# Replacing the zero-valued semaphore waits in the attention and epilogue stages with initial credits and skipped waits

A Trainium2 kernel in raw Bass, reviewed for correctness before it was run.

## The reference

~~~python
import numpy as np
import jax
import jax.numpy as jnp
def _softmax(x, axis=-1):
    return jax.nn.softmax(x, axis=axis)
def _gelu(x):
    return jax.nn.gelu(x, approximate=True)
def _silu(x):
    return jax.nn.silu(x)
def _sigmoid(x):
    return jax.nn.sigmoid(x)
def _layernorm(x, axis=-1, eps=1e-05):
    m = jnp.mean(x, axis=axis, keepdims=True)
    v = jnp.var(x, axis=axis, keepdims=True)
    return (x - m) / jnp.sqrt(v + eps)
def _scatter_add(tgt, idx, src, axis=0):
    return tgt.at[idx].add(src)
def _segment_sum(src, seg, n):
    return jax.ops.segment_sum(src, seg, n)
kernel_name = 'mk_adj_preln_d1_adj_r2_5029d9'
def setup_inputs(seed: int=0):
    np.random.seed(seed)
    _w = jnp.asarray
    def _rec_inputs():
        import jax
        import jax.numpy as jnp
        _gk = jax.random.key(seed)
        x = -0.0005207 + 1.001 * jax.random.normal(jax.random.fold_in(_gk, 1), (2048, 256), jnp.float32)
        _w = (1.0 + jnp.arange(2048, dtype=jnp.float32)) ** (-0.5)
        _w = _w / _w.mean()
        _pij = jnp.clip(0.00390625 * _w[:, None] * _w[None, :], 0.0, 1.0)
        _a = jax.random.uniform(jax.random.fold_in(_gk, 2), (2048, 2048)) < _pij
        adj = _a.astype(jnp.int32)
        _nm = jnp.ones((2048,), dtype=bool)
        nodemask = jnp.where(_nm, 1.0, 0.0).astype(jnp.int32)
        return (x, adj, nodemask)
    x, adj, nodemask = _rec_inputs()
    def _L0_gnn_setup():
        import jax, jax.numpy as jnp
        import numpy as np
        D = 256
        H = 8
        HD = D // H
        EPS = 1e-05
        NEG = -1e+30
        def layer_norm(x, scale, bias):
            mu = jnp.mean(x, axis=-1, keepdims=True)
            var = jnp.mean(jnp.square(x - mu), axis=-1, keepdims=True)
            return (x - mu) * jax.lax.rsqrt(var + EPS) * scale + bias
        key = jax.random.key(seed)
        ks = jax.random.split(key, 16)
        S = T = 2048
        inp = {'h_source': jax.random.normal(ks[0], (S, D), jnp.float32), 'h_target': jax.random.normal(ks[1], (T, D), jnp.float32), 'edge_mask': jax.random.randint(ks[2], (T, S), 0, 2, jnp.int32), 'source_mask': jnp.ones((S,), jnp.int32), 'target_mask': jnp.ones((T,), jnp.int32), 'ln1_scale': jnp.ones((D,), jnp.float32), 'ln1_bias': jnp.zeros((D,), jnp.float32), 'Wq': jax.random.normal(ks[3], (D, D), jnp.float32) / np.sqrt(D), 'bq': jnp.zeros((D,), jnp.float32), 'Wk': jax.random.normal(ks[4], (D, D), jnp.float32) / np.sqrt(D), 'bk': jnp.zeros((D,), jnp.float32), 'Wv': jax.random.normal(ks[5], (D, D), jnp.float32) / np.sqrt(D), 'bv': jnp.zeros((D,), jnp.float32), 'Wo': jax.random.normal(ks[6], (D, D), jnp.float32) / np.sqrt(D), 'bo': jnp.zeros((D,), jnp.float32), 'ln2_scale': jnp.ones((D,), jnp.float32), 'ln2_bias': jnp.zeros((D,), jnp.float32), 'W1': jax.random.normal(ks[7], (D, 4 * D), jnp.float32) / np.sqrt(D), 'W2': jax.random.normal(ks[8], (4 * D, D), jnp.float32) / np.sqrt(4 * D)}
        return inp
    _L0_gnn_all = _L0_gnn_setup()
    _L0_gnn_in = {k: v for k, v in _L0_gnn_all.items() if k in ('h_target', 'ln1_scale', 'ln1_bias', 'Wq', 'bq', 'Wk', 'bk', 'Wv', 'bv', 'Wo', 'bo', 'ln2_scale', 'ln2_bias', 'W1', 'W2')}
    del _L0_gnn_all
    return {'x': x, 'adj': adj, 'nodemask': nodemask, 'L0_gnn_h_target': _L0_gnn_in['h_target'], 'L0_gnn_ln1_scale': _L0_gnn_in['ln1_scale'], 'L0_gnn_ln1_bias': _L0_gnn_in['ln1_bias'], 'L0_gnn_Wq': _L0_gnn_in['Wq'], 'L0_gnn_bq': _L0_gnn_in['bq'], 'L0_gnn_Wk': _L0_gnn_in['Wk'], 'L0_gnn_bk': _L0_gnn_in['bk'], 'L0_gnn_Wv': _L0_gnn_in['Wv'], 'L0_gnn_bv': _L0_gnn_in['bv'], 'L0_gnn_Wo': _L0_gnn_in['Wo'], 'L0_gnn_bo': _L0_gnn_in['bo'], 'L0_gnn_ln2_scale': _L0_gnn_in['ln2_scale'], 'L0_gnn_ln2_bias': _L0_gnn_in['ln2_bias'], 'L0_gnn_W1': _L0_gnn_in['W1'], 'L0_gnn_W2': _L0_gnn_in['W2']}
def reference(x, adj, nodemask, L0_gnn_h_target, L0_gnn_ln1_scale, L0_gnn_ln1_bias, L0_gnn_Wq, L0_gnn_bq, L0_gnn_Wk, L0_gnn_bk, L0_gnn_Wv, L0_gnn_bv, L0_gnn_Wo, L0_gnn_bo, L0_gnn_ln2_scale, L0_gnn_ln2_bias, L0_gnn_W1, L0_gnn_W2):
    import jax
    import jax.numpy as jnp
    def _L0_gnn_ref(h_source, h_target, edge_mask, source_mask, target_mask, ln1_scale, ln1_bias, Wq, bq, Wk, bk, Wv, bv, Wo, bo, ln2_scale, ln2_bias, W1, W2):
        import jax, jax.numpy as jnp
        import numpy as np
        D = 256
        H = 8
        HD = D // H
        EPS = 1e-05
        NEG = -1e+30
        def layer_norm(x, scale, bias):
            mu = jnp.mean(x, axis=-1, keepdims=True)
            var = jnp.mean(jnp.square(x - mu), axis=-1, keepdims=True)
            return (x - mu) * jax.lax.rsqrt(var + EPS) * scale + bias
        smask = (source_mask == 1)[:, None]
        tmask = (target_mask == 1)[:, None]
        hs = layer_norm(h_source, ln1_scale, ln1_bias)
        ht = layer_norm(h_target, ln1_scale, ln1_bias)
        hs = jnp.where(smask, hs, 0.0)
        ht = jnp.where(tmask, ht, 0.0)
        T, S = (ht.shape[0], hs.shape[0])
        q = (ht @ Wq + bq).reshape(T, H, HD) / jnp.sqrt(jnp.float32(HD))
        k = (hs @ Wk + bk).reshape(S, H, HD)
        v = (hs @ Wv + bv).reshape(S, H, HD)
        logits = jnp.einsum('thd,shd->hts', q, k)
        logits = jnp.where(edge_mask[None] != 0, logits, NEG)
        probs = jax.nn.softmax(logits, axis=-1)
        ctx = jnp.einsum('hts,shd->thd', probs, v).reshape(T, D)
        attn = ctx @ Wo + bo
        attn = jnp.where(tmask, attn, 0.0)
        ht = ht + attn
        ht = layer_norm(ht, ln2_scale, ln2_bias)
        ht = jnp.where(tmask, ht, 0.0)
        ff = jax.nn.gelu(ht @ W1) @ W2
        return ht + ff
    h = jnp.maximum(_layernorm(x, axis=-1), 0.0)
    x = x + _L0_gnn_ref(h, L0_gnn_h_target, adj, nodemask, nodemask, L0_gnn_ln1_scale, L0_gnn_ln1_bias, L0_gnn_Wq, L0_gnn_bq, L0_gnn_Wk, L0_gnn_bk, L0_gnn_Wv, L0_gnn_bv, L0_gnn_Wo, L0_gnn_bo, L0_gnn_ln2_scale, L0_gnn_ln2_bias, L0_gnn_W1, L0_gnn_W2)
    return x
_drawn_inputs = setup_inputs
def setup_inputs(seed=0):
    import zlib
    import numpy as np
    out = dict(_drawn_inputs(seed))
    spreads = {'L0_gnn_ln1_scale': (1.0, 0.2),
     'L0_gnn_ln1_bias': (0.0, 0.1),
     'L0_gnn_bq': (0.0, 0.415),
     'L0_gnn_bk': (0.0, 0.8),
     'L0_gnn_bv': (0.0, 0.1),
     'L0_gnn_bo': (0.0, 0.1),
     'L0_gnn_ln2_scale': (1.0, 0.2),
     'L0_gnn_ln2_bias': (0.0, 0.1)}
    factors = {}
    for name, (base, spread) in spreads.items():
        noise = np.random.default_rng([zlib.crc32(name.encode()), seed]).standard_normal(out[name].shape)
        drawn = base * np.exp(spread * noise) if base else spread * noise
        out[name] = jnp.asarray(drawn.astype(out[name].dtype))
    for name, factor in factors.items():
        out[name] = (out[name] * factor).astype(out[name].dtype)
    return out
~~~

## The kernel before

This version passed the check below.

Parts that the change does not touch are left out, as marked.

~~~python
from contextlib import ExitStack
import concourse.bass as bass
from concourse import mybir
F32 = mybir.dt.float32
F16 = mybir.dt.float16
BF16 = mybir.dt.bfloat16
I32 = mybir.dt.int32
ALU = mybir.AluOpType
ACT = mybir.ActivationFunctionType
P = 128
N = 2048
D = 256
H = 8
HD = D // H
F = 4 * D
NT = N // P
DC = D // P
FC = F // P
TB = 512
TT = TB // P
NTB = N // TB
UNITS = NTB * H
STEPS = NT
PAIRS = STEPS // 2
AHEAD = 3
SHIFT_ROW = 3 * HD
VW = 2 * HD + 1
VS = VW + 1
CTX_TB = TT * H * VW
BLK32 = TT * N // 2
NEG = -1e30
EPS = 1e-5
INV_SQRT_HD = float(HD) ** -0.5
SHIFT_MAX = 60000.0
CREDIT = 2
CTX0 = 2176
assert CTX0 >= CTX_TB and BLK32 >= CTX_TB and CTX0 % 2 == 0
def bcast_rows(vec):
    return vec.partition_broadcast(P)
def gnn_kernel(nc, x, adj, nodemask, h_target, ln1_scale, ln1_bias, Wq, bq, Wk, bk, Wv, bv, Wo, bo,
               ln2_scale, ln2_bias, W1, W2, out):
    with ExitStack() as top:
        def sb(stack, name, shape, dt):
            return stack.enter_context(nc.sbuf_tensor(name, shape, dt))
        def psum(stack, name, shape, dt=F32):
            return stack.enter_context(nc.psum_tensor(name, shape, dt))
        def sem(name):
            return top.enter_context(nc.semaphore(name))
        mask_ctx = sb(top, "mask_ctx", [P, CTX0 + NTB * BLK32], F32)
        mask_nat = mask_ctx[:, CTX0:].bitcast(BF16).rearrange("p (t s) -> p t s", s=N)
        node_f = sb(top, "node_f", [P, NT], F32)
# ... lines 52 to 64 left out
def prologue(nc, sb, psum, sem, g):
# ... lines 66 to 69 left out
    with ExitStack() as mem:
        src = qT[:, UNITS // 2:, :].bitcast(F32).rearrange("p u t -> p (u t)").rearrange("p (t d) -> p t d", d=D)
        tgt = sb(mem, "tgt", [P, NT, D], F32)
        adj_in = [sb(mem, f"adj_in{i}", [P, N], I32) for i in range(2)]
        wkv = sb(mem, "wkv", [P, DC, 2, D], F32)
        wq = sb(mem, "wq", [P, DC, D], F32)
        spare = g["mask_ctx"]
        bias_kv = spare[:, 0:2 * D].rearrange("p (k d) -> p k d", k=2)
        bias_q = spare[:, 2 * D:3 * D]
        normed = [spare[:, (3 + i) * D:(4 + i) * D] for i in range(2)]
        assert 5 * D <= CTX0
        ln1_g = sb(mem, "ln1_g", [P, DC], F32)
        ln1_b = sb(mem, "ln1_b", [P, DC], F32)
        node_i = sb(mem, "node_i", [P, NT], I32)
        nT = [sb(mem, f"nT{i}", [P, DC, P], F32) for i in range(2)]
        kvf = [sb(mem, f"kvf{i}", [P, 2, D], F32) for i in range(2)]
        stack = [sb(mem, f"stack{i}", [P, H, P], F16) for i in range(2)]
# ... lines 87 to 93 left out
        neg_big = sb(mem, "neg_big", [P, NT], F32)
        tpose = [psum(mem, f"tpose{i}", [P, DC, P]) for i in range(2)]
        proj = [psum(mem, f"proj{i}", [P, 2, D]) for i in range(2)]
        stackT = [psum(mem, f"stackT{i}", [P, H, P], F16) for i in range(2)]
        WEIGHTS = 9 * 16
# ... lines 99 to 116 left out
        with nc.Block() as block:
# ... lines 118 to 136 left out
            @block.gpsimd
            def _(pool):
                for m in (ident32, ident16, identb):
                    nc.gpsimd.memset(m[:, :], 0.0).then_inc(ident_made, 1)
                pool.wait_ge(ident_made, 3)
                for m in (ident32, ident16, identb):
                    nc.gpsimd.affine_select(out=m[:, :], in_=m[:, :], compare_op=ALU.not_equal, fill=1.0, base=0,
                                            pattern=[[-1, P]], channel_multiplier=1).then_inc(ident_made, 1)
                for s in stack:
                    nc.gpsimd.memset(s[:, :, :], 0.0).then_inc(ident_made, 1)
                pool.wait_ge(ident_made, 8)
                for s in stack:
                    nc.gpsimd.memset(s[:, :, SHIFT_ROW:SHIFT_ROW + 1], 1.0).then_inc(ident_made, 1)
                nc.gpsimd.memset(v_sb[:, :, :, 2 * HD:VS], 1.0).then_inc(ident_made, 1)
                with pool.Fori(0, NT // 2) as i:
                    for b in range(2):
                        n = 2 * i + b
                        pool.wait_ge(hi_ready, n + 1)
                        nc.gpsimd.tensor_tensor(v_tile(n)[:, :, HD:2 * HD], heads(kvf[b][:, 1, :]),
                                                v_tile(n)[:, :, 0:HD], ALU.subtract).then_inc(v_lo, 1)
            @block.scalar
            def _(act):
# ... lines 159 to 169 left out
                def features(n, b):
                    act.wait_ge(tp_ready, n + 1 + CREDIT)
                    act.wait_ge(proj_ready, n + 1)
                    for c in range(DC):
                        last = nc.scalar.activation(nT[b][:, c, :], tpose[b][:, c, :], ACT.Identity,
                                                    bias=ln1_b[:, c:c + 1], scale=ln1_g[:, c:c + 1])
                    last.then_inc(nT_ready, 1)
                def high_parts(n, b, kind):
                    act.wait_ge(kv_ready, n + 1 + CREDIT)
                    act.wait_ge(stT_ready, n + 1)
                    kq = heads(kvf[b][:, 0, :]).unsqueeze(2).to_broadcast([P, H, 2, HD])
                    st = stack[b][:, :, :].rearrange("p h (r d) -> p h r d", r=4)
                    if kind == "target":
                        nc.scalar.activation(st[:, :, 0:3:2, :], kq, ACT.Copy).then_inc(hi_ready, 1)
                        return
                    nc.scalar.activation(st[:, :, 0:2, :], kq, ACT.Copy)
                    nc.scalar.activation(v_tile(n)[:, :, 0:HD], heads(kvf[b][:, 1, :]), ACT.Copy).then_inc(hi_ready, 1)
                def degrees(n, b, i):
# ... lines 188 to 206 left out
            def _(dve):
# ... lines 208 to 212 left out
                def spread(tiles, mean, done):
# ... lines 214 to 219 left out
                    link(nc.vector.tensor_tensor(tmp[:, 2, :], me, mo, ALU.add))
                    link(nc.vector.tensor_scalar(mean[:, :], tmp[:, 2, :], 0.5, None, ALU.mult))
                    link(nc.vector.tensor_tensor(tmp[:, 0, :], tmp[:, 0, :], tmp[:, 0, :], ALU.mult))
                    link(nc.vector.scalar_tensor_tensor(out=tmp[:, 1, :], in0=tmp[:, 0, :], scalar=D / 4.0,
                                                        in1=tmp[:, 1, :], op0=ALU.mult, op1=ALU.add))
                    nc.vector.tensor_scalar(tmp[:, 3, :], tmp[:, 1, :], 1.0 / D, EPS, ALU.mult, ALU.add).then_inc(var_ready, 1)
                def normalize(n, b, tiles, m, mean, rstd):
                    dve.wait_ge(tp_ready, n + 1)
                    nc.vector.tensor_scalar(normed[b][:, :], tiles[:, bass.ds(m, 1), :].rearrange("p t d -> p (t d)"),
                                            mean[:, bass.ds(m, 1)], rstd[:, bass.ds(m, 1)],
                                            ALU.subtract, ALU.mult).then_inc(norm_done, 1)
                dve.sem_inc(mask_done, CREDIT)
                dve.wait_ge(src_in, 16)
                spread(src, s_mean, 1)
# ... lines 234 to 237 left out
                dve.wait_ge(wts_in, WEIGHTS)
                link(nc.vector.tensor_scalar(node_f[:, :], node_i[:, :], 1.0, None, ALU.is_equal))
                dve.wait_ge(relu_done, NT)
                spread(src, s_mean, 2)
# ... lines 242 to 247 left out
                def project(n, b, kind):
# ... lines 249 to 263 left out
                    dve.wait_ge(q_raw, m + 1)
                    nc.vector.tensor_scalar(kvf[b][:, 0, :], kvf[b][:, 1, :], q_scale[:, bass.ds(m, 1)], None,
                                            ALU.mult).then_inc(kv_ready, 1)
                def make_mask(n, b):
# ... lines 268 to 313 left out
                def target_tile(blk, t, more):
# ... lines 315 to 319 left out
                    stack_out(n, t % 2, q_place(blk, t))
                with dve.Fori(0, NTB - 1) as blk:
                    for t in range(TT):
                        target_tile(blk, t, True)
                for t in range(TT):
                    target_tile(NTB - 1, t, t < TT - 1)
                dve.wait_ge(stT_done, 2 * NT + CREDIT)
            @block.tensor
            def _(pe):
                for s in (nT_ready, proj_ready, kv_ready, stack_ready, stT_ready, stT_done, v_lo, tp_ready):
                    pe.sem_inc(s, CREDIT)
                pe.wait_ge(ident_made, 11)
                pe.wait_ge(wts_in, WEIGHTS)
                wkv_c = wkv[:, :, :, :].rearrange("p c k d -> p c (k d)")
                def turn(n, b):
                    pe.wait_ge(norm_done, n + 1)
                    pe.wait_ge(nT_ready, n + 1)
                    for c in range(DC):
                        last = nc.tensor.transpose(tpose[b][:, c, :], normed[b][:, c * P:(c + 1) * P], ident32[:, :])
                    last.then_inc(tp_ready, 1)
                def project(n, b, w, width):
                    pe.wait_ge(nT_ready, n + 1 + CREDIT)
                    pe.wait_ge(kv_ready, n + 1)
                    for c in range(DC):
                        last = nc.tensor.matmul(proj[b][:, 0:width, :].rearrange("p k d -> p (k d)"), nT[b][:, c, :],
                                                w[:, c, :], start=(c == 0), stop=(c == DC - 1))
                    last.then_inc(proj_ready, 1)
                def turn_stack(n, b):
# ... lines 348 to 379 left out
def attention(nc, sb, psum, sem, g):
    kT, qT, v_sb, mask_nat, mask_ctx = g["kT"], g["qT"], g["v_sb"], g["mask_nat"], g["mask_ctx"]
    ident16, identb = g["ident16"], g["identb"]
    SLOTS = 4
    MASK_UNITS = UNITS - H
    PER_UNIT = NT // H
    LEAD = 2
    with ExitStack() as mem:
# ... lines 388 to 402 left out
        ctx_done = sem("ctx_done")
        ctx_out = sem("ctx_out")
        early_ready = sem("early_ready")
        max_done = sem("max_done")
        small = sem("small")
        shift_zero, shift_ready = sem("shift_zero"), sem("shift_ready")
        row_ready, row_done = sem("row_ready"), sem("row_done")
        mT_ready, mT_done = sem("mT_ready"), sem("mT_done")
        def prob_hi(slot):
            return prob[:, slot, :].bitcast(BF16).rearrange("p (t two) -> p t two", two=2)[:, :, 1]
# ... lines 413 to 419 left out
        with nc.Block() as block:
            @block.tensor
            def _(pe):
                pe.sem_inc(ctx_done, SLOTS)
                def scores(u, m, at=None):
                    n = u * STEPS + m
                    if m == 0:
                        pe.wait_ge(row_done, u + 1)
                    pe.wait_ge(exp_done, n + 1)
                    nc.tensor.matmul(score[m % 2][:, :], kT[:, bass.ds(u % H, 1), m * P:(m + 1) * P],
                                     qT[:, bass.ds(u, 1), :], start=True, stop=False)
                    nc.tensor.matmul(score[m % 2][:, :], identb[:, :], mask_T[:, bass.ds((u // H) % 2, 1), m, :],
                                     start=False, stop=True).then_inc(score_ready, 1)
                def early_scores(w, s):
                    k, half = s // 2, s % 2
                    if half == 0:
                        pe.wait_ge(max_done, w * PAIRS + k + 1)
                    last = nc.tensor.matmul(early[k % 2][:, half * TB:(half + 1) * TB],
                                            qT[:, bass.ds(w, 1), (s // 4) * P:(s // 4 + 1) * P],
                                            kT[:, bass.ds(w % H, 1), (s % 4) * TB:(s % 4 + 1) * TB], start=True, stop=True)
                    if half == 1:
                        last.then_inc(early_ready, 1)
                def shift_row(w, masks):
                    pe.wait_ge(shift_ready, w + 1)
                    pe.wait_ge(mT_done, masks)
                    for t in range(TT):
                        last = nc.tensor.matmul(turned[0:SHIFT_ROW + 1, t * P:(t + 1) * P], shift[:, t, :], ident16[:, :],
                                                start=True, stop=True)
                    last.then_inc(row_ready, 1)
                def turn_mask(blk, st, rows, masks):
                    pe.wait_ge(row_done, rows)
                    pe.wait_ge(mT_done, masks)
                    for t in range(TT):
                        last = nc.tensor.transpose(
                            turned_b[:, t * P:(t + 1) * P],
                            mask_nat[:, bass.ds(blk * TT + t, 1), bass.ds(st * P, P)].rearrange("p t s -> p (t s)"),
                            identb[:, :])
                    last.then_inc(mT_ready, 1)
                def context(u, m):
                    n = u * STEPS + m
                    if m == 0:
                        pe.wait_ge(ctx_out, u)
                    pe.wait_ge(lo_odd if m % 2 else lo_even, u * (STEPS // 2) + m // 2 + 1)
                    for t in range(TT):
                        cols = slice(t * P, (t + 1) * P)
                        v_h = v_sb[:, m, bass.ds(u % H, 1), 0:VW]
                        nc.tensor.matmul(ctx[:, t, :], prob_hi(m % SLOTS)[:, cols], v_h, start=(m == 0 and t == 0),
                                         stop=False, skip_group_check=True)
                        last = nc.tensor.matmul(ctx[:, t, :], prob_lo[:, m % SLOTS, cols], v_h, start=False,
                                                stop=(m == STEPS - 1), skip_group_check=True)
                    last.then_inc(ctx_done, 1)
                with pe.Fori(0, NT) as st:
                    turn_mask(0, st, 0, st)
                pe.wait_ge(shift_zero, 1)
                for s in range(STEPS):
                    early_scores(0, s)
                shift_row(0, NT)
                for s in range(STEPS):
                    early_scores(1, s)
                for m in range(AHEAD):
                    scores(0, m)
                def unit(u, mask, early_too, more):
                    turned_before = NT + PER_UNIT * u if mask else NT * NTB
                    for s in range(STEPS):
                        if s + AHEAD < STEPS:
                            scores(u, s + AHEAD)
                        elif more:
                            scores(u + 1, s + AHEAD - STEPS)
                        if early_too:
                            for q in ([0, 1] if s == 0 else [s + 1] if s + 1 < STEPS else []):
                                early_scores(u + LEAD, q)
                        context(u, s)
                        if s == 4 and more:
                            shift_row(u + 1, turned_before)
                        if mask and s in (7, 11):
                            k = (s - 7) // 4
                            turn_mask(u // H + 1, (u % H) * PER_UNIT + k, u + 2, turned_before + k)
                every_unit(pe, unit)
            @block.scalar
            def _(act):
                def exponential(u, m):
                    n = u * STEPS + m
                    act.wait_ge(score_ready, n + 1)
                    act.wait_ge(ctx_done, n + 1)
                    nc.scalar.activation(prob[:, m % SLOTS, :], score[m % 2][:, :], ACT.Exp).then_inc(exp_done, 1)
                def mask_out(j, buf, st):
                    act.wait_ge(mT_ready, j + 1)
                    nc.scalar.activation(mask_T[:, bass.ds(buf, 1), bass.ds(st, 1), :].rearrange("p b s t -> p (b s t)"),
                                         turned_b, ACT.Copy).then_inc(mT_done, 1)
                def row_out(w):
                    act.wait_ge(row_ready, w + 1)
                    nc.scalar.activation(qT[SHIFT_ROW:SHIFT_ROW + 1, bass.ds(w, 1), :].rearrange("p u t -> p (u t)"),
                                         turned[SHIFT_ROW:SHIFT_ROW + 1, :], ACT.Copy).then_inc(row_done, 1)
                def context_out(u):
                    act.wait_ge(ctx_done, (u + 1) * STEPS + SLOTS)
                    dst = mask_ctx[:, bass.ds((u // H) * BLK32, CTX_TB)].rearrange("p (t h w) -> p t h w", t=TT, h=H)
                    nc.scalar.activation(dst[:, :, bass.ds(u % H, 1), :].rearrange("p t h w -> p t (h w)"), ctx[:, :, :],
                                         ACT.Copy).then_inc(ctx_out, 1)
                act.sem_inc(exp_done, 2)
                with act.Fori(0, NT) as st:
                    mask_out(st, 0, st)
                row_out(0)
                for m in range(AHEAD):
                    exponential(0, m)
                def unit(u, mask, early_too, more):
                    for s in range(STEPS):
                        if s + AHEAD < STEPS:
                            exponential(u, s + AHEAD)
                        elif more:
                            exponential(u + 1, s + AHEAD - STEPS)
                        if s == 5 and more:
                            row_out(u + 1)
                        if mask and s in (8, 12):
                            k = (s - 8) // 4
                            mask_out(NT + PER_UNIT * u + k, (u // H + 1) % 2, (u % H) * PER_UNIT + k)
                    context_out(u)
                every_unit(act, unit)
# ... lines 537 to 540 left out
            @block.gpsimd
            def _(pool):
                low_part(nc.gpsimd, 0, 1, lo_odd)
                low_part(nc.gpsimd, 0, 3, lo_odd)
                def unit(u, mask, early_too, more):
                    for m in range(5, STEPS + 4, 2):
                        if m < STEPS:
                            low_part(nc.gpsimd, u, m, lo_odd)
                        elif more:
                            low_part(nc.gpsimd, u + 1, m - STEPS, lo_odd)
                every_unit(pool, unit)
            @block.vector
            def _(dve):
                def maxima(w, k, blk):
                    dve.wait_ge(early_ready, w * PAIRS + k + 1)
                    dve.wait_ge(max_done, w * PAIRS + k + 1)
                    dve.nop(nofuse=True)
                    half = slice((k % 2) * (N // 2), (k % 2 + 1) * (N // 2))
                    nc.vector.tensor_tensor_reduce(out=masked[k % 2][:, :], in0=early[k % 2][:, :],
                                                   in1=mask_nat[:, blk * TT + k // 2, half], scale=1.0, scalar=-3.0e38,
                                                   op0=ALU.add, op1=ALU.max, accum_out=half_max[:, k:k + 1]).then_inc(max_done, 1)
                def negated(w):
                    dve.wait_ge(max_done, (w + 1) * PAIRS + 2)
                    pair = half_max[:, :].rearrange("p (t two) -> p t two", two=2)
                    nc.vector.tensor_tensor(row_max[:, :], pair[:, :, 0], pair[:, :, 1], ALU.max).then_inc(small, 1)
                    dve.wait_ge(small, w + 1)
                    dve.wait_ge(row_ready, w)
                    nc.vector.tensor_scalar(shift[:, :, SHIFT_ROW], row_max[:, :], -1.0, -SHIFT_MAX, ALU.mult,
                                            ALU.max).then_inc(shift_ready, 1)
                dve.sem_inc(max_done, 2)
                nc.vector.memset(shift[:, :, :], 0.0).then_inc(shift_zero, 1)
                dve.wait_ge(shift_zero, 1)
                for w in range(LEAD):
                    for k in range(PAIRS):
                        maxima(w, k, 0)
                    negated(w)
                for m in (0, 2):
                    low_part(nc.vector, 0, m, lo_even)
                def unit(u, blk, more):
                    for k in range(PAIRS):
                        if blk is not None:
                            maxima(u + LEAD, k, blk)
                        m = 2 * k + 4
                        if m < STEPS:
                            low_part(nc.vector, u, m, lo_even)
                        elif more:
                            low_part(nc.vector, u + 1, m - STEPS, lo_even)
                    if blk is not None:
                        negated(u + LEAD)
                for blk in range(NTB):
                    with dve.Fori(max(blk * H - LEAD, 0), (blk + 1) * H - LEAD) as u:
                        unit(u, blk, True)
                unit(UNITS - 2, None, True)
                unit(UNITS - 1, None, False)
def epilogue(nc, sb, psum, sem, g):
    mask_ctx, node_f, ht_mean, ht_rstd, ident32 = (
        g["mask_ctx"], g["node_f"], g["ht_mean"], g["ht_rstd"], g["ident32"])
    with ExitStack() as mem:
        res = sb(mem, "res", [P, NT, D], F32)
        xin = sb(mem, "xin", [P, NT, D], F32)
        wo = sb(mem, "wo", [P, DC, D], F32)
        w1 = sb(mem, "w1", [P, DC, F], F32)
        w2 = sb(mem, "w2", [P, FC, D], F32)
        vecs = sb(mem, "vecs", [P, 5, D], F32)
        rden = sb(mem, "rden", [P, TT * H], F32)
        h2 = sb(mem, "h2", [P, TT, D], F32)
        csum = sb(mem, "csum", [P, TT * H, HD], F32)
        cnorm = sb(mem, "cnorm", [P, TT, D], F32)
        fT = sb(mem, "fT", [P, DC, TB], F32)
        act_T = sb(mem, "act_T", [P, FC, TB], F32)
        yout = [sb(mem, f"yout{i}", [P, D], F32) for i in range(2)]
        stats = sb(mem, "stats2", [P, NT, 6], F32)
        tmp = sb(mem, "tmp2", [P, 4, NT], F32)
        mean = sb(mem, "mean2", [P, NT], F32)
        rstd = sb(mem, "rstd2", [P, NT], F32)
        tp = [psum(mem, f"tp{c}", [P, TB]) for c in range(DC)]
        row = [psum(mem, f"row{i}", [P, D]) for i in range(2)]
        up = [psum(mem, f"up{i}", [P, TB]) for i in range(2)]
        loads, link_s = sem("loads"), sem("link_s")
        cn_sum, cn_ready, y_ready = sem("cn_sum"), sem("cn_ready"), sem("y_ready")
        rden_ready = sem("rden_ready")
        tp_r, fT_r, row_r, row_f = sem("tp_r"), sem("fT_r"), sem("row_r"), sem("row_f")
        var2, std2, stat2 = sem("var2"), sem("std2"), sem("stat2")
        h2_ready, res_ready = sem("h2_ready"), sem("res_ready")
        up_r, gelu_r = sem("up_r"), sem("gelu_r")
        y_out, stored = sem("y_out"), [sem(f"stored{i}") for i in range(2)]
        LOADS = 10 * 16
        def rows(t4):
            return bass.ds(t4 * TT, TT)
        with nc.Block() as block:
            @block.sync
            def _(sp):
                sp.dma_start(res[:, :, :], g["h_target"].rearrange("(t p) d -> p t d", p=P)).then_inc(loads, 16)
                sp.dma_start(wo[:, :, :], g["Wo"].rearrange("(c p) n -> p c n", p=P)).then_inc(loads, 16)
                for i, v in enumerate(("ln1_scale", "ln1_bias", "bo", "ln2_scale", "ln2_bias")):
                    sp.dma_start(vecs[:, i, :], bcast_rows(g[v])).then_inc(loads, 16)
                sp.dma_start(w1[:, :, :], g["W1"].rearrange("(c p) n -> p c n", p=P)).then_inc(loads, 16)
                sp.dma_start(w2[:, :, :], g["W2"].rearrange("(c p) n -> p c n", p=P)).then_inc(loads, 16)
                sp.dma_start(xin[:, :, :], g["x"].rearrange("(t p) d -> p t d", p=P)).then_inc(loads, 16)
                out_rows = g["out"].rearrange("(i two p) d -> p i two d", two=2, p=P)
                with sp.Fori(0, NT // 2) as i:
                    for b in range(2):
                        sp.wait_ge(y_out, 2 * i + b + 1 + CREDIT)
                        sp.dma_start(out_rows[:, bass.ds(i, 1), b, :], yout[b][:, :]).then_inc(stored[b], 16)
                for b in range(2):
                    sp.wait_ge(stored[b], (NT // 2) * 16)
            @block.gpsimd
            def _(pool):
                with pool.Fori(0, NTB) as k:
                    raw = mask_ctx[:, bass.ds(k * BLK32, CTX_TB)].rearrange("p (a w) -> p a w", w=VW)
                    pool.wait_ge(cn_ready, k)
                    nc.gpsimd.tensor_tensor(csum[:, :, :], raw[:, :, 0:HD], raw[:, :, HD:2 * HD], ALU.add).then_inc(cn_sum, 1)
                    pool.wait_ge(cn_sum, k + 1)
                    pool.wait_ge(rden_ready, k + 1)
                    pool.wait_ge(tp_r, DC * k)
                    nc.gpsimd.tensor_tensor(cnorm[:, :, :].rearrange("p t (h d) -> p (t h) d", h=H), csum[:, :, :],
                                            rden[:, :].unsqueeze(2).to_broadcast([P, TT * H, HD]),
                                            ALU.mult).then_inc(cn_ready, 1)
                with pool.Fori(0, NTB) as k:
                    pool.wait_ge(h2_ready, k + 1)
                    nc.gpsimd.tensor_tensor(xin[:, rows(k), :], xin[:, rows(k), :], h2[:, :, :],
                                            ALU.add).then_inc(res_ready, 1)
            @block.scalar
            def _(act):
                def turned_out(k, products, ups):
                    for c in range(DC):
                        act.wait_ge(tp_r, DC * k + c + 1)
                        if c == 0:
                            act.wait_ge(row_r, products)
                            act.wait_ge(up_r, ups)
                        nc.scalar.activation(fT[:, c, :], tp[c][:, :], ACT.Copy).then_inc(fT_r, 1)
                with act.Fori(0, NTB) as k:
                    turned_out(k, TT * k, 0)
                act.wait_ge(var2, 1)
                nc.scalar.activation(rstd[:, :], tmp[:, 3, :], ACT.Sqrt).then_inc(std2, 1)
                with act.Fori(0, NTB) as k:
                    turned_out(k + NTB, NT, FC * k)
                    for f in range(FC):
                        act.wait_ge(up_r, FC * k + f + 1)
                        if f == 0:
                            act.wait_ge(row_r, NT + TT * k)
                        nc.scalar.activation(act_T[:, f, :], up[f % 2][:, :], ACT.Gelu_apprx_tanh).then_inc(gelu_r, 1)
            @block.vector
            def _(dve):
                chain = [0]
                def link(ins):
                    chain[0] += 1
                    ins.then_inc(link_s, 1)
                    dve.wait_ge(link_s, chain[0])
                def spread(scalars, shape):
                    return scalars.unsqueeze(len(scalars.shape)).to_broadcast(shape)
                def per_tile(vec):
                    return vec.unsqueeze(1).to_broadcast([P, NT, D])
                dve.wait_ge(loads, LOADS)
                all_rows = [P, NT, D]
                link(nc.vector.tensor_tensor(res[:, :, :], res[:, :, :], spread(ht_mean[:, :], all_rows), ALU.subtract))
                link(nc.vector.tensor_tensor(res[:, :, :], res[:, :, :], spread(ht_rstd[:, :], all_rows), ALU.mult))
                link(nc.vector.tensor_tensor(res[:, :, :], res[:, :, :], per_tile(vecs[:, 0, :]), ALU.mult))
                link(nc.vector.tensor_tensor(res[:, :, :], res[:, :, :], per_tile(vecs[:, 1, :]), ALU.add))
                link(nc.vector.tensor_tensor(res[:, :, :], res[:, :, :], per_tile(vecs[:, 2, :]), ALU.add))
                with dve.Fori(0, NTB) as k:
                    raw = mask_ctx[:, bass.ds(k * BLK32, CTX_TB)].rearrange("p (a w) -> p a w", w=VW)
                    dve.wait_ge(cn_ready, k)
                    nc.vector.reciprocal(rden[:, :], raw[:, :, VW - 1]).then_inc(rden_ready, 1)
                    for t in range(TT):
                        n = k * TT + t
                        nb = bass.ds(n, 1)
                        dve.wait_ge(row_r, n + 1)
                        row_t = res[:, nb, :].rearrange("p t d -> p (t d)")
                        nc.vector.tensor_tensor(row_t, row[t % 2][:, :], row_t, ALU.add).then_inc(row_f, 1)
                        dve.wait_ge(row_f, n + 1 + CREDIT)
                        nc.vector.tensor_scalar(row_t, row_t, node_f[:, nb], None, ALU.mult).then_inc(y_ready, 1)
                        dve.wait_ge(y_ready, n + 1)
                        nc.vector.bn_stats(stats[:, nb, :], row_t).then_inc(stat2, 1)
                dve.wait_ge(stat2, NT)
                me, qe, mo, qo = (stats[:, :, i] for i in (1, 2, 4, 5))
                link(nc.vector.tensor_tensor(tmp[:, 0, :], me, mo, ALU.subtract))
                link(nc.vector.tensor_tensor(tmp[:, 1, :], qe, qo, ALU.add))
                link(nc.vector.tensor_tensor(tmp[:, 2, :], me, mo, ALU.add))
                link(nc.vector.tensor_scalar(mean[:, :], tmp[:, 2, :], 0.5, None, ALU.mult))
                link(nc.vector.tensor_tensor(tmp[:, 0, :], tmp[:, 0, :], tmp[:, 0, :], ALU.mult))
                link(nc.vector.scalar_tensor_tensor(out=tmp[:, 1, :], in0=tmp[:, 0, :], scalar=D / 4.0,
                                                    in1=tmp[:, 1, :], op0=ALU.mult, op1=ALU.add))
                nc.vector.tensor_scalar(tmp[:, 3, :], tmp[:, 1, :], 1.0 / D, EPS, ALU.mult, ALU.add).then_inc(var2, 1)
                dve.wait_ge(std2, 1)
                link(nc.vector.reciprocal(rstd[:, :], rstd[:, :]))
                def second_norm(k):
                    r = res[:, k * TT:(k + 1) * TT, :]
                    block_rows = [P, TT, D]
                    ts = slice(k * TT, (k + 1) * TT)
                    for vec, op in ((spread(mean[:, ts], block_rows), ALU.subtract), (spread(rstd[:, ts], block_rows), ALU.mult),
                                    (vecs[:, 3, :].unsqueeze(1).to_broadcast(block_rows), ALU.mult),
                                    (vecs[:, 4, :].unsqueeze(1).to_broadcast(block_rows), ALU.add)):
                        link(nc.vector.tensor_tensor(r, r, vec, op))
                    dve.wait_ge(tp_r, DC * (k + NTB))
                    dve.wait_ge(res_ready, k)
                    nc.vector.tensor_tensor(h2[:, :, :], r, spread(node_f[:, ts], block_rows), ALU.mult).then_inc(h2_ready, 1)
                def store_rows(k):
                    dve.wait_ge(res_ready, k + 1)
                    for t in range(TT):
                        b, n = t % 2, k * TT + t
                        i = k * (TT // 2) + t // 2
                        dve.wait_ge(row_r, NT + n + 1)
                        dve.wait_ge(stored[b], 16 * i)
                        nc.vector.tensor_tensor(yout[b][:, :], row[b][:, :], xin[:, n, :], ALU.add).then_inc(y_out, 1)
                second_norm(0)
                for k in range(NTB):
                    if k + 1 < NTB:
                        second_norm(k + 1)
                    store_rows(k)
            @block.tensor
            def _(pe):
                for s in (row_f, y_out, gelu_r):
                    pe.sem_inc(s, CREDIT)
                def turn(j, tile):
                    pe.wait_ge(fT_r, DC * j)
                    for c in range(DC):
                        for t in range(TT):
                            last = nc.tensor.transpose(tp[c][:, t * P:(t + 1) * P], tile(t, c), ident32[:, :])
                        last.then_inc(tp_r, 1)
                pe.wait_ge(loads, LOADS)
                with pe.Fori(0, NTB) as k:
                    pe.wait_ge(cn_ready, k + 1)
                    turn(k, lambda t, c: cnorm[:, t, c * P:(c + 1) * P])
                    pe.wait_ge(fT_r, DC * (k + 1))
                    for t in range(TT):
                        pe.wait_ge(row_f, k * TT + t + 1)
                        for c in range(DC):
                            last = nc.tensor.matmul(row[t % 2][:, :], fT[:, c, t * P:(t + 1) * P], wo[:, c, :],
                                                    start=(c == 0), stop=(c == DC - 1))
                        last.then_inc(row_r, 1)
                pe.wait_ge(row_f, NT + CREDIT)
                with pe.Fori(0, NTB) as k:
                    pe.wait_ge(h2_ready, k + 1)
                    turn(k + NTB, lambda t, c: h2[:, t, c * P:(c + 1) * P])
                    pe.wait_ge(fT_r, DC * (k + NTB + 1))
                    for f in range(FC):
                        pe.wait_ge(gelu_r, FC * k + f + 1)
                        for c in range(DC):
                            last = nc.tensor.matmul(up[f % 2][:, :], w1[:, c, f * P:(f + 1) * P], fT[:, c, :],
                                                    start=(c == 0), stop=(c == DC - 1))
                        last.then_inc(up_r, 1)
                    pe.wait_ge(gelu_r, FC * (k + 1) + CREDIT)
                    for t in range(TT):
                        pe.wait_ge(y_out, k * TT + t + 1)
                        for f in range(FC):
                            last = nc.tensor.matmul(row[t % 2][:, :], act_T[:, f, t * P:(t + 1) * P], w2[:, f, :],
                                                    start=(f == 0), stop=(f == FC - 1))
                        last.then_inc(row_r, 1)
_INS = ["x", "adj", "nodemask", "L0_gnn_h_target", "L0_gnn_ln1_scale", "L0_gnn_ln1_bias", "L0_gnn_Wq", "L0_gnn_bq",
        "L0_gnn_Wk", "L0_gnn_bk", "L0_gnn_Wv", "L0_gnn_bv", "L0_gnn_Wo", "L0_gnn_bo", "L0_gnn_ln2_scale",
        "L0_gnn_ln2_bias", "L0_gnn_W1", "L0_gnn_W2"]
def kernel(**inputs):
# ... lines 794 to 799 left out
    for name in _INS:
        a = np.ascontiguousarray(inputs[name])
        arrays[f"in_{name}"] = a
        args.append(nc.dram_tensor(f"in_{name}", a.shape, mb.dt.from_np(a.dtype), kind="ExternalInput").ap())
    out = nc.dram_tensor("out_y", (N, D), mb.dt.from_np(np.dtype("float32")), kind="ExternalOutput").ap()
# ... lines 805 to 808 left out
~~~

## The change

Several hand-placed waits in the attention and epilogue blocks compare a semaphore with zero on their first trip. The change removes these empty waits. Seven semaphores (`mT_done`, `ctx_out`, `cn_ready`, `tp_r`, `fT_r`, `row_r`, `up_r`) get one credit at the start of their block, and every threshold on them rises by one. Where a zero threshold is known in Python, as for `row_ready`, `res_ready`, `stored[b]` and the first `turn_mask` loop, the wait is left out instead.

~~~diff
--- before.py
+++ after.py
@@ -440,16 +440,17 @@
                     if half == 1:
                         last.then_inc(early_ready, 1)
                 def shift_row(w, masks):
                     pe.wait_ge(shift_ready, w + 1)
-                    pe.wait_ge(mT_done, masks)
+                    pe.wait_ge(mT_done, masks + 1)
                     for t in range(TT):
                         last = nc.tensor.matmul(turned[0:SHIFT_ROW + 1, t * P:(t + 1) * P], shift[:, t, :], ident16[:, :],
                                                 start=True, stop=True)
                     last.then_inc(row_ready, 1)
                 def turn_mask(blk, st, rows, masks):
-                    pe.wait_ge(row_done, rows)
-                    pe.wait_ge(mT_done, masks)
+                    if rows is not None:
+                        pe.wait_ge(row_done, rows)
+                    pe.wait_ge(mT_done, masks + 1)
                     for t in range(TT):
                         last = nc.tensor.transpose(
                             turned_b[:, t * P:(t + 1) * P],
                             mask_nat[:, bass.ds(blk * TT + t, 1), bass.ds(st * P, P)].rearrange("p t s -> p (t s)"),
@@ -457,9 +458,9 @@
                     last.then_inc(mT_ready, 1)
                 def context(u, m):
                     n = u * STEPS + m
                     if m == 0:
-                        pe.wait_ge(ctx_out, u)
+                        pe.wait_ge(ctx_out, u + 1)
                     pe.wait_ge(lo_odd if m % 2 else lo_even, u * (STEPS // 2) + m // 2 + 1)
                     for t in range(TT):
                         cols = slice(t * P, (t + 1) * P)
                         v_h = v_sb[:, m, bass.ds(u % H, 1), 0:VW]
@@ -468,9 +469,9 @@
                         last = nc.tensor.matmul(ctx[:, t, :], prob_lo[:, m % SLOTS, cols], v_h, start=False,
                                                 stop=(m == STEPS - 1), skip_group_check=True)
                     last.then_inc(ctx_done, 1)
                 with pe.Fori(0, NT) as st:
-                    turn_mask(0, st, 0, st)
+                    turn_mask(0, st, None, st)
                 pe.wait_ge(shift_zero, 1)
                 for s in range(STEPS):
                     early_scores(0, s)
                 shift_row(0, NT)
@@ -515,8 +516,10 @@
                     dst = mask_ctx[:, bass.ds((u // H) * BLK32, CTX_TB)].rearrange("p (t h w) -> p t h w", t=TT, h=H)
                     nc.scalar.activation(dst[:, :, bass.ds(u % H, 1), :].rearrange("p t h w -> p t (h w)"), ctx[:, :, :],
                                          ACT.Copy).then_inc(ctx_out, 1)
                 act.sem_inc(exp_done, 2)
+                act.sem_inc(ctx_out, 1)
+                act.sem_inc(mT_done, 1)
                 with act.Fori(0, NT) as st:
                     mask_out(st, 0, st)
                 row_out(0)
                 for m in range(AHEAD):
@@ -563,9 +566,10 @@
                     dve.wait_ge(max_done, (w + 1) * PAIRS + 2)
                     pair = half_max[:, :].rearrange("p (t two) -> p t two", two=2)
                     nc.vector.tensor_tensor(row_max[:, :], pair[:, :, 0], pair[:, :, 1], ALU.max).then_inc(small, 1)
                     dve.wait_ge(small, w + 1)
-                    dve.wait_ge(row_ready, w)
+                    if not (isinstance(w, int) and w == 0):
+                        dve.wait_ge(row_ready, w)
                     nc.vector.tensor_scalar(shift[:, :, SHIFT_ROW], row_max[:, :], -1.0, -SHIFT_MAX, ALU.mult,
                                             ALU.max).then_inc(shift_ready, 1)
                 dve.sem_inc(max_done, 2)
                 nc.vector.memset(shift[:, :, :], 0.0).then_inc(shift_zero, 1)
@@ -647,13 +651,13 @@
             @block.gpsimd
             def _(pool):
                 with pool.Fori(0, NTB) as k:
                     raw = mask_ctx[:, bass.ds(k * BLK32, CTX_TB)].rearrange("p (a w) -> p a w", w=VW)
-                    pool.wait_ge(cn_ready, k)
+                    pool.wait_ge(cn_ready, k + 1)
                     nc.gpsimd.tensor_tensor(csum[:, :, :], raw[:, :, 0:HD], raw[:, :, HD:2 * HD], ALU.add).then_inc(cn_sum, 1)
                     pool.wait_ge(cn_sum, k + 1)
                     pool.wait_ge(rden_ready, k + 1)
-                    pool.wait_ge(tp_r, DC * k)
+                    pool.wait_ge(tp_r, DC * k + 1)
                     nc.gpsimd.tensor_tensor(cnorm[:, :, :].rearrange("p t (h d) -> p (t h) d", h=H), csum[:, :, :],
                                             rden[:, :].unsqueeze(2).to_broadcast([P, TT * H, HD]),
                                             ALU.mult).then_inc(cn_ready, 1)
                 with pool.Fori(0, NTB) as k:
@@ -663,23 +667,23 @@
             @block.scalar
             def _(act):
                 def turned_out(k, products, ups):
                     for c in range(DC):
-                        act.wait_ge(tp_r, DC * k + c + 1)
+                        act.wait_ge(tp_r, DC * k + c + 2)
                         if c == 0:
-                            act.wait_ge(row_r, products)
-                            act.wait_ge(up_r, ups)
+                            act.wait_ge(row_r, products + 1)
+                            act.wait_ge(up_r, ups + 1)
                         nc.scalar.activation(fT[:, c, :], tp[c][:, :], ACT.Copy).then_inc(fT_r, 1)
                 with act.Fori(0, NTB) as k:
                     turned_out(k, TT * k, 0)
                 act.wait_ge(var2, 1)
                 nc.scalar.activation(rstd[:, :], tmp[:, 3, :], ACT.Sqrt).then_inc(std2, 1)
                 with act.Fori(0, NTB) as k:
                     turned_out(k + NTB, NT, FC * k)
                     for f in range(FC):
-                        act.wait_ge(up_r, FC * k + f + 1)
+                        act.wait_ge(up_r, FC * k + f + 2)
                         if f == 0:
-                            act.wait_ge(row_r, NT + TT * k)
+                            act.wait_ge(row_r, NT + TT * k + 1)
                         nc.scalar.activation(act_T[:, f, :], up[f % 2][:, :], ACT.Gelu_apprx_tanh).then_inc(gelu_r, 1)
             @block.vector
             def _(dve):
                 chain = [0]
@@ -699,14 +703,14 @@
                 link(nc.vector.tensor_tensor(res[:, :, :], res[:, :, :], per_tile(vecs[:, 1, :]), ALU.add))
                 link(nc.vector.tensor_tensor(res[:, :, :], res[:, :, :], per_tile(vecs[:, 2, :]), ALU.add))
                 with dve.Fori(0, NTB) as k:
                     raw = mask_ctx[:, bass.ds(k * BLK32, CTX_TB)].rearrange("p (a w) -> p a w", w=VW)
-                    dve.wait_ge(cn_ready, k)
+                    dve.wait_ge(cn_ready, k + 1)
                     nc.vector.reciprocal(rden[:, :], raw[:, :, VW - 1]).then_inc(rden_ready, 1)
                     for t in range(TT):
                         n = k * TT + t
                         nb = bass.ds(n, 1)
-                        dve.wait_ge(row_r, n + 1)
+                        dve.wait_ge(row_r, n + 2)
                         row_t = res[:, nb, :].rearrange("p t d -> p (t d)")
                         nc.vector.tensor_tensor(row_t, row[t % 2][:, :], row_t, ALU.add).then_inc(row_f, 1)
                         dve.wait_ge(row_f, n + 1 + CREDIT)
                         nc.vector.tensor_scalar(row_t, row_t, node_f[:, nb], None, ALU.mult).then_inc(y_ready, 1)
@@ -731,18 +735,20 @@
                     for vec, op in ((spread(mean[:, ts], block_rows), ALU.subtract), (spread(rstd[:, ts], block_rows), ALU.mult),
                                     (vecs[:, 3, :].unsqueeze(1).to_broadcast(block_rows), ALU.mult),
                                     (vecs[:, 4, :].unsqueeze(1).to_broadcast(block_rows), ALU.add)):
                         link(nc.vector.tensor_tensor(r, r, vec, op))
-                    dve.wait_ge(tp_r, DC * (k + NTB))
-                    dve.wait_ge(res_ready, k)
+                    dve.wait_ge(tp_r, DC * (k + NTB) + 1)
+                    if k > 0:
+                        dve.wait_ge(res_ready, k)
                     nc.vector.tensor_tensor(h2[:, :, :], r, spread(node_f[:, ts], block_rows), ALU.mult).then_inc(h2_ready, 1)
                 def store_rows(k):
                     dve.wait_ge(res_ready, k + 1)
                     for t in range(TT):
                         b, n = t % 2, k * TT + t
                         i = k * (TT // 2) + t // 2
-                        dve.wait_ge(row_r, NT + n + 1)
-                        dve.wait_ge(stored[b], 16 * i)
+                        dve.wait_ge(row_r, NT + n + 2)
+                        if i > 0:
+                            dve.wait_ge(stored[b], 16 * i)
                         nc.vector.tensor_tensor(yout[b][:, :], row[b][:, :], xin[:, n, :], ALU.add).then_inc(y_out, 1)
                 second_norm(0)
                 for k in range(NTB):
                     if k + 1 < NTB:
@@ -751,19 +757,21 @@
             @block.tensor
             def _(pe):
                 for s in (row_f, y_out, gelu_r):
                     pe.sem_inc(s, CREDIT)
+                for s in (cn_ready, tp_r, fT_r, row_r, up_r):
+                    pe.sem_inc(s, 1)
                 def turn(j, tile):
-                    pe.wait_ge(fT_r, DC * j)
+                    pe.wait_ge(fT_r, DC * j + 1)
                     for c in range(DC):
                         for t in range(TT):
                             last = nc.tensor.transpose(tp[c][:, t * P:(t + 1) * P], tile(t, c), ident32[:, :])
                         last.then_inc(tp_r, 1)
                 pe.wait_ge(loads, LOADS)
                 with pe.Fori(0, NTB) as k:
-                    pe.wait_ge(cn_ready, k + 1)
+                    pe.wait_ge(cn_ready, k + 2)
                     turn(k, lambda t, c: cnorm[:, t, c * P:(c + 1) * P])
-                    pe.wait_ge(fT_r, DC * (k + 1))
+                    pe.wait_ge(fT_r, DC * (k + 1) + 1)
                     for t in range(TT):
                         pe.wait_ge(row_f, k * TT + t + 1)
                         for c in range(DC):
                             last = nc.tensor.matmul(row[t % 2][:, :], fT[:, c, t * P:(t + 1) * P], wo[:, c, :],
@@ -772,9 +780,9 @@
                 pe.wait_ge(row_f, NT + CREDIT)
                 with pe.Fori(0, NTB) as k:
                     pe.wait_ge(h2_ready, k + 1)
                     turn(k + NTB, lambda t, c: h2[:, t, c * P:(c + 1) * P])
-                    pe.wait_ge(fT_r, DC * (k + NTB + 1))
+                    pe.wait_ge(fT_r, DC * (k + NTB + 1) + 1)
                     for f in range(FC):
                         pe.wait_ge(gelu_r, FC * k + f + 1)
                         for c in range(DC):
                             last = nc.tensor.matmul(up[f % 2][:, :], w1[:, c, f * P:(f + 1) * P], fT[:, c, :],
~~~

## The check

The check is the build for the chip, then a run in the instruction-level simulator with its race detector on. The run must end, and the outputs must be finite and agree with the reference within bounds. The ways it can end:

A. it passes
B. a data race: two accesses to the same memory (SBUF, PSUM or DRAM) that nothing orders, a PSUM bank conflict among them
C. a semaphore race: a wait that different increments can meet, or an increment or clear that is not ordered with a wait and can change what the wait sees
D. deadlock or hang: instructions wait on each other for ever, whether the build finds the cycle, the simulator stops, or the run times out
E. NaN or inf turns up in an output or on the way
F. wrong values: finite, but they differ from the reference by more than the check allows
G. a read of memory that was never written or still holds another tile's data, or an access out of bounds
H. the build refuses the kernel: no space, an operand or instruction that the hardware rules do not allow, or a check of the builder such as low-precision accumulation
I. the chip stops the program with an error

## The review, before the run

The largest risk is a wait on a credited semaphore that did not move by one. A consumer left unshifted would run one event early, which is a race. A producer left uncredited would hang. Each semaphore is taken in turn.

**`mT_done`.** ACT adds 1 and then one per `mask_out`. The two waits shown, in `shift_row` and `turn_mask`, both use `masks + 1`. At st=0 PE needs 1, which only the credit can supply, because `mask_out(0)` needs `mT_ready` from PE. The total is 1 + 16 + 24·2 = 65. The late units wait for `NT * NTB + 1` = 65, which is reached exactly.

**`ctx_out`.** ACT adds 1 and then one per unit. PE waits for `u + 1`, so `ctx` is overwritten only after u copies. The first real increment needs `ctx_done` from PE's context matmuls, so it cannot stand in for the credit.

**`cn_ready`.** PE adds 1 and Pool adds one per block. Pool and DVE wait for `k + 1`, PE for `k + 2`. Pool's increment k needs `rden_ready >= k + 1`, which DVE issues after its own `cn_ready` wait. Pool also cannot start the next `cnorm` before `tp_r >= DC * k + 1`. No increment can therefore replace another.

**`tp_r`.** The credit and all increments come from PE.
- Pool waits for `DC * k + 1`.
- ACT waits for `DC * k + c + 2`.
- DVE waits for `DC * (k + NTB) + 1`, which is 9 at k=0: the credit plus eight transposes groups of the first loop.

**`fT_r`.** PE gives the credit, ACT increments and only PE waits. All three waits gained one. ACT's first increment needs `tp_r >= 2`, after PE's own wait for 1.

**`row_r`.** The credit and increments come from PE.
- ACT waits for `products + 1` and `NT + TT * k + 1`.
- DVE waits for `n + 2` and `NT + n + 2`.
- The last wait needs 33, and PE gives 1 + 16 + 16.

**`up_r`.** ACT waits for `ups + 1` and `FC * k + f + 2`. In ACT's first loop the value stays at 1, because the up matmuls need `fT_r >= DC * (NTB + 1) + 1`, which only ACT's second loop supplies.

**Semaphores left alone.** `row_f`, `y_out` and `gelu_r` keep `CREDIT` and their old thresholds.

**Deadlock.** PE issues its epilogue credits before `pe.wait_ge(loads, LOADS)`, and ACT issues its credits before its first loop. No credit sits behind a wait that depends on it.

**Credit form.** `exp_done` was already credited by ACT and then incremented by ACT activations. `tp_ready` was credited and incremented by PE, and `kv_ready` was credited by PE and incremented by DVE. All three forms passed before, so the race detector accepts the pattern where no increment can stand in for the credit.

**Omitted waits.** `row_done >= 0`, `row_ready >= 0`, `res_ready >= 0` and `stored[b] >= 0` ordered nothing. `isinstance(w, int) and w == 0` short-circuits for the loop value `u + LEAD`, which is never below 2. In `store_rows`, k, t and i are Python integers, so `if i > 0` is resolved at build time. The true reuses of `yout` (i ≥ 1) and `h2` (k ≥ 1) still wait. After the omission in `negated`, `dve.wait_ge(small, w + 1)` still separates the `row_max` write from its read.

**Memory and numerics.** No operand, shape, address, bank, dtype or arithmetic instruction changes. Reads of unwritten data, NaN and numerical drift have no new source.

**Build.** The new thresholds are affine in loop values, of the same kind as the existing `u + 1` and `n + 1 + CREDIT`. No semaphore is added.

The place that deserves the least trust is the omitted text around `low_part` and `every_unit`. An unshifted wait on `mT_done` or `ctx_out` there would pass one event early. By its uses, `low_part` handles `prob` and `prob_lo` and `every_unit` only drives loops, so neither has a reason to touch those two semaphores.

Chances: A 0.92, B 0.02, C 0.025, D 0.015, E 0.002, F 0.005, G 0.003, H 0.008, I 0.002.

Forecast: A

## The result

The version passed the check.

## Which parts matter

Each of these was run through the same check:

- the change without its part at lines 667 to 703 (from `act.wait_ge(tp_r, DC * k + c + 1)`) of the kernel before: read memory that it had not written, or went out of bounds ("RuntimeError: Attempt to read data for psum tensor tp0 (id: 13) accessed memory that's potentially conflicting with /   - score0 (line 46, ")
- the change without its part at lines 708 to 744 (from `dve.wait_ge(row_r, n + 1)`) of the kernel before: read memory that it had not written, or went out of bounds ("RuntimeError: Attempt to read data for psum tensor row0 (id: 15) accessed memory that's potentially conflicting with /   - early0 (line 46, ")
- the change without its part at lines 755 to 776 (from `def turn(j, tile):`) of the kernel before: deadlocked ("DeadlockException: Deadlock detected! / simulate(): machine quiescent with 5 timeline(s) still parked — deadlock: /   core 0 I-4436: parked on SemWait { wait: SyncWait { sync_type: semaphore, id: 145, ant_name: Some("cn_ready"), wait_mode: sem_ge_reg, wait_value: None, wait_reg: Some("PE_tmp_4432") }, receive_overhead_ns: 12 }")

## Why

The version passes because each credit and the thresholds on its semaphore moved together. Waits that were left out had compared a value with zero, so they had ordered nothing. The three runs with a part left out show what happens when the two halves come apart in the epilogue.

**Consumers on ACT.** PE now adds 1 to `tp_r`, and ACT waits for `DC * k + c + 2`. On the first trip with c = 0 that is 2: the credit plus the transposes into `tp[0]`.
- With the old `act.wait_ge(tp_r, DC * k + c + 1)` the threshold is 1, which the credit alone meets. The `row_r` and `up_r` waits would be for 0.
- ACT would then read `tp[0]` before PE had written it. The run without this part stopped on exactly that tensor, whose bytes conflict with `score0`.
- The same part holds DVE's `cn_ready` wait and the Gelu waits. The run stopped before it could say anything about those alone.

**Consumers on DVE.** `row_r` starts at 1 and DVE waits for `n + 2`. At n = 0 the old `n + 1` is met by the credit, and the add would read `row[0]` ahead of the first `wo` product. The run without this part stopped on `row0`, conflicting with `early0`. The later changes in that part, in `second_norm` and `store_rows`, were not separated.

**The credits themselves.** The part from `def turn(j, tile):` carries the five inserted credits and PE's raised waits.
- In PE's code order, the first trip's `pe.wait_ge(cn_ready, k + 1)` comes after `pe.wait_ge(loads, LOADS)` and before `turn`.
- The increment it needs is on Pool's `cnorm` multiply. In Pool's order that multiply stands after Pool's own raised wait, `pool.wait_ge(cn_ready, k + 1)`, which also needs 1.
- Without the credit Pool waits for a value that only its own later instruction would produce, and PE waits behind Pool. DVE needs the same 1, ACT waits for `tp_r` and the store loop waits for `y_out`.
- That fits the five parked timelines and the printed wait on `cn_ready`.

**Reuse of buffers (by reading).**
- `cnorm` is rewritten at k = 1 only after `tp_r >= 3`: the credit and both transpose groups of the first trip.
- `rden` is rewritten at k = 1 only after `cn_ready >= 2`, so after the first multiply.
- `fT` is rewritten at k = 1 only after `row_r >= 5`: the credit and four products.

An unshifted threshold in these places would ask for one event fewer. None of those slips was run on its own; the run without the ACT part held two of them (`cn_ready` on DVE, `row_r` on ACT) but stopped on its first read of `tp[0]`.

**Attention (by reading).** ACT credits `mT_done` and `ctx_out` before its first loop, and PE waits for `masks + 1` and `u + 1`. The last mask count is 1 + 16 + 48 = 65, which equals `NT * NTB + 1`. Leaving `pe.wait_ge(ctx_out, u)` would let unit 1 write `ctx` without waiting for the copy of unit 0. This was not run.

**Omitted waits.** `row_done`, `row_ready`, `res_ready` and `stored[b]` lose only their zero-valued waits; the later trips still wait.

The runs do not show whether any one raised threshold outside the first trips is needed, since each failing run stopped at its first fault. Whether the credits improve anything over the passing version before is not shown either.

## On a chip

The credits are sequencer increments that claim no finished work, so the PSUM page's warning that such an increment does not mark completion does not touch them. They do assume that every semaphore starts at zero. Whether that holds on a repeated execution on a chip, and how real engine timing behaves, nothing shown settles.

## The review in hindsight

The forecast was right. What decided it was going through the semaphores one at a time, giving the credit, the incrementing engine and most thresholds with numbers, and for most of them checking that no real increment could stand in for the credit. The `cn_ready` paragraph is the clearest case: the run without the PE part parked on that semaphore, as "A producer left uncredited would hang" says.

One statement was imprecise. "A consumer left unshifted would run one event early, which is a race" names only one outcome. In the two runs with unshifted consumers the first trip read `tp0` and `row0` before PE had written them, and the tool reported conflicting memory from `score0` and `early0`. The code shows why: the credit alone meets a first threshold of 1, and the PSUM tensor has no earlier write in the epilogue. This did not affect the forecast.

## What to carry to other kernels

When a semaphore gains an initial credit, list every wait on it on every engine and check that each threshold rose by the same amount. Do the first trip separately. On its first trip a consumer left behind can be released by the credit alone and read a buffer that has not been filled; on later trips it can start one event early. A missing credit can park an engine on a value that only its own later instruction would produce. Runs with one part of the change left out showed the first-trip read, and a deadlock that the code explains by the missing credit.
